# A change to a kernel

A Trainium2 kernel in raw Bass. Each change is traced through the code before it is run; then its result is given, and at the end why.

## The inputs

From the reference program:

~~~python
kernel_name = 'mk_metaformer_d2_conv_nchw128_r2_895375'
~~~

The reference program's inputs, by name, type and shape:

~~~text
x: float32 [8, 64, 112, 112]
L0_conv_wq: float32 [32, 64]
L0_conv_wk: float32 [32, 64]
L0_conv_wv: float32 [32, 64]
L0_conv_wo: float32 [64, 32]
L0_conv_bn_gamma: float32 [64]
L0_conv_bn_beta: float32 [64]
L0_conv_bn_mean: float32 [64]
L0_conv_bn_var: float32 [64]
L0_ffn_router_w: float32 [64, 8]
L0_ffn_router_b: float32 [8]
L0_ffn_expert_w: float32 [8, 64, 64]
L0_ffn_expert_b: float32 [8, 64]
L1_conv_pos: float32 [1, 64, 8, 8]
L1_conv_W_in: float32 [64, 256]
L1_conv_conv_w: float32 [128, 4]
L1_conv_conv_b: float32 [128]
L1_conv_W_xproj: float32 [128, 36]
L1_conv_W_dt: float32 [4, 128]
L1_conv_b_dt: float32 [128]
L1_conv_A_log: float32 [128, 16]
L1_conv_Dp: float32 [128]
L1_conv_W_out: float32 [128, 64]
L1_ffn_gate_w: float32 [32, 64]
L1_ffn_gate_b: float32 [32]
L1_ffn_weight1: float32 [32, 65, 256]
L1_ffn_weight2: float32 [32, 257, 64]
~~~

## The kernel

This version passes the check below. Parts that the changes do not touch are left out, as marked.

~~~python
from contextlib import ExitStack
import concourse.bass as bass
from concourse import mybir
F32 = mybir.dt.float32
BF16 = mybir.dt.bfloat16
U32 = mybir.dt.uint32
ALU = mybir.AluOpType
ACT = mybir.ActivationFunctionType
AX = mybir.AxisListType
P = 128
C = 64
WIN = 7
WT = WIN * WIN
WP = 64
NE = 8
WS = 8
ST = WS * WS
CONV = 4
NS = 16
RK = 4
DI = 128
EC = 32
HID = 256
TOPK = 8
BANK = 512
SLOTS = 2
RESET = 1.0e15
BIG = 1.0e30
UNIT = 16
TILES = 2 * UNIT
RA = 4
RH = 8
RC = 8
SMALL = 17
TAKEN = -3.0e38
def banks(n):
    return [(a, min(a + BANK, n)) for a in range(0, n, BANK)]
def program(nc, x, wq, wk, wv, wo, gamma, beta, mean, var, router_w, router_b, expert_w, expert_b,
            pos, w_in, conv_w, conv_b, w_xproj, w_dt, b_dt, a_log, d_skip, w_out,
            gate_w, gate_b, weight1, weight2, out, x2, x3, logits, tokens):
    B, _, H, W = x.shape
    HW = H * W
    NP = B // 2
    TA = WIN * W
    NWA = W // WIN
    SA = H // WIN
    TB = WS * W
    NWB = W // WS
    SB = H // WS
    NCH = TB // P
    def pairs(t):
        return t.rearrange("(k i) c h w -> k (i c) (h w)", i=2)
    x_v, out_v = pairs(x), pairs(out)
    with ExitStack() as top:
        def sbuf(name, shape, dt=F32, on=top):
            return on.enter_context(nc.sbuf_tensor(name, shape, dt))
        def psum(name, shape, dt=F32, on=top):
            return on.enter_context(nc.psum_tensor(name, shape, dt))
        phase_sems = []
        def new_sem(name, turn=0):
            handle = nc.alloc_semaphore(name=name)
            phase_sems.append(handle)
            if turn:
                nc.sync.sem_inc(handle, turn)
            return handle
        def end_phase():
            nc.clear_and_free_semaphores(phase_sems)
            phase_sems.clear()
            nc.all_engine_barrier()
        def new_sems(name, n=SLOTS, turn=0):
            return [new_sem(f"{name}{i}", turn) for i in range(n)]
        ident = sbuf("ident", [P, P])
        center = sbuf("center", [P, P])
# ... lines 74 to 101 left out
        w_exp = sbuf("w_exp", [P, NE // 2, C], on=own)
        b_exp = sbuf("b_exp", [2 * NE, P], on=own)
        with ExitStack() as st:
# ... lines 105 to 120 left out
            acts = new_sem("setup_acts")
            prods = new_sem("setup_prods")
            dves = new_sem("setup_dves")
            loads = []
            for i in range(2):
                c0 = C * i
                loads += [
                    (wq2[:, i, :], wq), (wv2[:, i, :], wv),
                    (w_router[c0:c0 + C, NE * i:NE * i + NE], router_w),
                    (w_exp[c0:c0 + C, :, :], expert_w.rearrange("(p e) d c -> e d p c", e=2)[i]),
                    (pos_t[c0:c0 + C, :], pos.rearrange("a c h w -> (a c) (h w)")),
                    (w_in_t[c0:c0 + C, :], w_in),
                    (w_gate[c0:c0 + C, EC * i:EC * i + EC], gate_w.rearrange("e c -> c e")),
                    (b_gate[EC * i:EC * i + EC, :], gate_b.rearrange("(e a) -> e a", a=1)),
                ]
                loads.append((b_exp[NE * i:NE * i + NE, c0:c0 + C], expert_b))
            for n, v in enumerate((gamma, beta, mean, var)):
                loads.append((bn_row[:, n, :], v.partition_broadcast(P)))
            for b in range(4):
                for m in range(4):
                    loads.append((decay[:, b, m:m + 1], a_log.rearrange("(b j) (m n) -> b m j n", j=32, n=4)[b, m]))
            loads += [
                (wk_t[:, :], wk), (wo_t[:, :], wo.rearrange("o m -> m o")),
                (b_router[:, :], router_b.partition_broadcast(P)),
                (taps[:, :, :].rearrange("p d k -> p (d k)"), conv_w.rearrange("d k -> (d k)").partition_broadcast(P)),
                (conv_bias[:, :], conv_b.rearrange("(c a) -> c a", a=1)),
                (wx2[:, 0:2 * NS], w_xproj[:, RK:]), (wx2[:, 2 * NS:], w_xproj[:, RK:]), (wx4[:, :], w_xproj[:, 0:RK].rearrange("d r -> r d")),
                (wdt[:, :], w_dt), (dt_bias[:, :], b_dt.rearrange("(c a) -> c a", a=1)),
                (skip_col[:, :], d_skip.rearrange("(c a) -> c a", a=1)),
                (w_out_t[:, :], w_out),
            ]
            with nc.Block() as block:
                @block.sync
                def _(sp):
                    sp.wait_ge(zeroed, 7)
                    for dst, src in loads:
                        with nc.allow_non_contiguous_dma(reason="small weights, once"):
                            sp.dma_start(dst, src).then_inc(loaded, 16)
                    sp.wait_ge(loaded, 16 * len(loads))
                @block.gpsimd
                def _(pool):
                    g = nc.gpsimd
                    n = [0]
                    def link(ins):
                        n[0] += 1
                        ins.then_inc(masks, 1)
                        pool.wait_ge(masks, n[0])
                    def mark(t, pattern, base=0):
                        link(g.affine_select(out=t, in_=t, compare_op=ALU.not_equal, fill=1.0, base=base,
                                             pattern=pattern, channel_multiplier=1))
# ... lines 171 to 181 left out
                def _(act):
                    act.wait_ge(zeroed, 10)
                    act.wait_ge(loaded, 16 * len(loads))
                    nc.scalar.activation(inv_row[:], bn_row[:, 3, :], ACT.Ln, bias=eps_bn[:]).then_inc(acts, 1)
                    act.wait_ge(acts, 1)
                    nc.scalar.activation(inv_row[:], inv_row[:], ACT.Exp, scale=-0.5).then_inc(acts, 1)
                    nc.scalar.activation(decay[:], decay[:], ACT.Exp).then_inc(acts, 1)
                @block.tensor
                def _(pe):
                    pe.wait_ge(loaded, 16 * len(loads))
                    nc.tensor.matmul(pq[:, 0:C], wq2[:].rearrange("m i c -> m (i c)"), wk_t[:],
                                     start=True, stop=True).then_inc(prods, 1)
                    nc.tensor.matmul(pv[:, 0:C], wv2[:].rearrange("m i c -> m (i c)"), wo_t[:],
                                     start=True, stop=True).then_inc(prods, 1)
                    nc.tensor.matmul(pd[:, 0:DI], wx4[:], wdt[:], start=True, stop=True).then_inc(prods, 1)
                @block.vector
                def _(dve):
# ... lines 199 to 209 left out
                    def link(ins):
                        n[0] += 1
                        ins.then_inc(dves, 1)
                        dve.wait_ge(dves, n[0])
# ... lines 214 to 232 left out
        def phase_a():
            HALF = SA // SLOTS
            with ExitStack() as st:
                def sb(name, shape, dt=F32):
                    return [sbuf(f"{name}{i}", shape, dt, st) for i in range(SLOTS)]
# ... lines 238 to 246 left out
                x1 = sb("a_x1", [P, TA])
# ... lines 248 to 258 left out
                gates_d = nc.dram_tensor("d_gates", [SLOTS, 2 * NE, TA], F32, kind="Internal").ap()
                pa = [psum(f"a_pa{i}", [P, 2 * BANK], F32, st) for i in range(SLOTS)]
                pb = [psum(f"a_pb{i}", [P, 2 * BANK], F32, st) for i in range(SLOTS)]
                def sems(name, turn=1):
                    return new_sems("a_" + name, SLOTS, turn)
                pads_zero = new_sem("a_pads")
                x_loaded, stored = sems("loaded", 16), sems("stored", 16)
                xc_ready, sq_ready, var_ready, ln_ready, rstd_ready = (sems(n) for n in ("xc", "sq", "var", "ln", "rstd"))
                xw_ready = sems("xw", 2)
                t_ready, ts_ready, score_ready, max_ready, sub_ready, exp_ready, sum_ready, rec_ready, prob_ready = (
                    sems(n) for n in ("t", "ts", "score", "max", "sub", "exp", "sum", "rec", "prob"))
                tr_ready, pt_ready, v_ready, vw_ready, o_ready, x1_ready = (
                    sems(n) for n in ("tr", "pt", "v", "vw", "o", "x1"))
                xc2_ready, sq2_ready, var2_ready, ln2_ready, rstd2_ready, xn_ready = (
                    sems(n) for n in ("xc2_", "sq2_", "var2_", "ln2_", "rstd2_", "xn"))
                rout_ready, expl_ready, gtr_ready, gt_ready = (sems(n) for n in ("rout", "expl", "gtr", "gt"))
                small = sems("small", SMALL)
                xg_ready, copied, gates_stored = sems("xg", NE), sems("copied", 32), sems("gst", 16)
                gate_in = new_sems("a_gatein", NE, 16)
                acc_ready, res_ready = sems("acc"), sems("res")
                nc.all_engine_barrier()
                def win(t):
                    return t[:].rearrange("p (r w c) -> p r w c", r=WIN, c=WIN)
                def by_win(t):
                    return t[:, :, 0:WT].rearrange("p w (r c) -> p r w c", r=WIN)
                T = NP * HALF
                def halves(eng, half):
                    half(0, 1, None, None)
                    with eng.Fori(1, T) as it:
                        half(1, it, 0, it)
                        half(0, it + 1, 1, it)
                    half(1, T, 0, T)
                    half(None, None, 1, T)
                with nc.Block() as block:
                    @block.sync
                    def _(sp):
                        def load(s, k, j, it):
                            sp.wait_ge(x1_ready[s], it)
                            sp.dma_start(xt[s][:], x_v[k, :, bass.ds((j * SLOTS + s) * TA, TA)]).then_inc(x_loaded[s], 16)
                        def store(s, it):
                            sp.wait_ge(res_ready[s], it + 1)
                            sp.dma_start(x2[:, bass.ds(((it - 1) * SLOTS + s) * TA, TA)], res[s][:]).then_inc(stored[s], 16)
                        def copies(s, it):
                            sp.wait_ge(xn_ready[s], it + 1)
                            for i in range(2):
                                src = xn[s][C * i:C * i + C, :]
                                for e in range(2):
                                    sp.dma_start(xd[2 * s + i][C * e:C * e + C, :], src).then_inc(copied[s], 16)
                        def gates(m, im):
                            own_no, other_no = 16 * im + 16, im + m
                            if not isinstance(im, int):
                                own_no, other_no = sp.snap(own_no), sp.snap(other_no)
                            sp.wait_ge(gt_ready[m], im + 1)
                            sp.dma_start(gates_d[m], gt[m][:]).then_inc(gates_stored[m], 16)
                            sp.wait_ge(acc_ready[1 - m], other_no)
                            sp.wait_ge(gates_stored[m], own_no)
                            for x in range(NE):
                                r0 = NE * (x % 2) + 2 * (x // 2)
                                src = gates_d[m, r0:r0 + 2, :].unsqueeze(1).broadcast_to([2, C, TA])
                                sp.dma_start(xg[x][:], src).then_inc(gate_in[x], 16)
                        load(0, 0, 0, 1)
                        load(1, 0, 0, 1)
                        load(0, 0, 1, 2)
                        copies(0, 1)
                        gates(0, 1)
                        load(1, 0, 1, 2)
                        copies(1, 1)
                        store(0, 1)
# ... lines 327 to 346 left out
                            sp.wait_ge(stored[s], 16 * (T + 1))
                    @block.gpsimd
                    def _(pool):
                        for s in range(SLOTS):
                            nc.gpsimd.memset(xw[s][:], 0.0).then_inc(pads_zero, 1)
                            nc.gpsimd.memset(pr[s][:], 0.0).then_inc(pads_zero, 1)
                        def half(s, it, m, im):
                            if m is None:
                                return
                            pool.wait_ge(copied[m], 64 * im + 32)
                            for x in range(NE):
                                pool.wait_ge(gate_in[x], 32 * im + 16 * m)
                                nc.gpsimd.tensor_tensor(xg[x][:], xd[2 * m + x % 2][:], xg[x][:], ALU.mult).then_inc(xg_ready[m], 1)
                        halves(pool, half)
                    @block.scalar
                    def _(act):
                        a = nc.scalar.activation
                        def half(s, it, m, im):
                            if m is not None:
                                act.wait_ge(small[m], SMALL * im + 3)
                                a(ex[m][:], lg[m][:], ACT.Exp).then_inc(expl_ready[m], 1)
                            if s is not None:
                                act.wait_ge(xc_ready[s], it + 1)
                                a(sq[s][:], pa[s][:, 0:TA], ACT.Square).then_inc(sq_ready[s], 1)
                                act.wait_ge(var_ready[s], it + 1)
                                a(sq[s][:], pb[s][:, 0:TA], ACT.Ln, bias=eps_6[:]).then_inc(ln_ready[s], 1)
                                act.wait_ge(ln_ready[s], it + 1)
                                a(sq[s][:], sq[s][:], ACT.Exp, scale=-0.5).then_inc(rstd_ready[s], 1)
                            if m is not None:
                                act.wait_ge(gtr_ready[m], im + 1)
                                a(gt[m][:].rearrange("g (r w) -> g r w", r=WIN),
                                  pb[m][0:2 * NE, 0:WIN * P].rearrange("g (r w) -> g r w", r=WIN)[:, :, 0:W], ACT.Copy).then_inc(gt_ready[m], 1)
                            if s is not None:
                                act.wait_ge(t_ready[s], it + 1)
                                a(ts[s][:].rearrange("p w t -> p (w t)"), pb[s][:, 0:NWA * WP], ACT.Copy).then_inc(ts_ready[s], 1)
                                act.wait_ge(sub_ready[s], it + 1)
                                a(pr[s][:, :, 0:WT], pr[s][:, :, 0:WT], ACT.Exp).then_inc(exp_ready[s], 1)
                                act.wait_ge(tr_ready[s], it + 1)
                                a(pt[s][:].rearrange("p w t -> p (w t)"), pb[s][:, 0:NWA * WP], ACT.Copy).then_inc(pt_ready[s], 1)
                                act.wait_ge(xc2_ready[s], it + 1)
                                a(sq[s][:], pa[s][:, 0:TA], ACT.Square).then_inc(sq2_ready[s], 1)
                                act.wait_ge(var2_ready[s], it + 1)
                                a(sq[s][:], pb[s][:, 0:TA], ACT.Ln, bias=eps_bn[:]).then_inc(ln2_ready[s], 1)
                                act.wait_ge(ln2_ready[s], it + 1)
                                a(sq[s][:], sq[s][:], ACT.Exp, scale=-0.5).then_inc(rstd2_ready[s], 1)
# ... lines 392 to 395 left out
                    def _(dve):
# ... lines 397 to 399 left out
                        bias = b_router[0:W, :].unsqueeze(1).broadcast_to(shape)
                        def half(s, it, m, im):
                            if s is not None:
                                score = pa[s][:].rearrange("p (w t) -> p w t", t=WP)[:, :, 0:WT]
# ... lines 404 to 406 left out
                            def chain(n):
                                dve.wait_ge(small[m], SMALL * im + n)
                            if m is not None:
                                dve.wait_ge(rout_ready[m], im + 1)
                                v.tensor_tensor(lg[m][:], pa[m][0:W, 0:2 * WIN * NE].rearrange("p (r e) -> p r e", e=NE), bias,
                                                ALU.add).then_inc(small[m], 1)
# ... lines 413 to 421 left out
                                v.tensor_tensor(o1[m][:], cd[m][:], wide, ALU.is_equal).then_inc(small[m], 1)
                                dve.wait_ge(expl_ready[m], im + 1)
                                chain(6)
                                v.scalar_tensor_tensor(lg[m][:], o1[m][:], -BIG, lg[m][:], ALU.mult, ALU.add).then_inc(small[m], 1)
# ... lines 426 to 451 left out
                            if s is not None:
# ... lines 453 to 463 left out
                                v.tensor_tensor(vw[s][:], pa[s][:, 0:NWA * WP].rearrange("p (w t) -> p w t", t=P),
                                                shift[:].unsqueeze(1).broadcast_to([P, NWA // 2, P]), ALU.add).then_inc(vw_ready[s], 1)
                                dve.wait_ge(o_ready[s], it + 1)
                                v.tensor_tensor(win(x1[s]), by_win(pb[s][:].rearrange("p (w t) -> p w t", t=WP)), win(xt[s]),
                                                ALU.add).then_inc(x1_ready[s], 1)
                                dve.wait_ge(rstd2_ready[s], it + 1)
                                v.tensor_tensor(xn[s][:], pa[s][:, 0:TA], sq[s][:], ALU.mult).then_inc(xn_ready[s], 1)
                            if m is not None:
                                dve.wait_ge(acc_ready[m], im + 1)
                                dve.wait_ge(stored[m], 16 * im)
                                v.tensor_tensor(res[m][:], pa[m][:, 0:TA], x1[m][:], ALU.add).then_inc(res_ready[m], 1)
                        dve.wait_ge(pads_zero, 2 * SLOTS)
                        halves(dve, half)
                    @block.tensor
                    def _(pe):
                        mm = nc.tensor.matmul
                        def strip(dst, weight, src):
                            for a, b in banks(TA):
                                last = mm(dst[:, a:b], weight, src[:, a:b], start=True, stop=True)
                            return last
                        def half(s, it, m, im):
                            def experts(pair):
                                pe.wait_ge(xg_ready[m], NE * im + 2 * pair + 2)
                                for a, b in banks(TA):
                                    for i in range(2):
                                        mm(pa[m][C * i:C * i + C, a:b], w_exp[:, pair, :], xg[2 * pair + i][:, a:b],
                                           start=(pair == 0), stop=False)
                            if s is not None:
                                pe.wait_ge(x_loaded[s], 16 * it + 16)
                                pe.wait_ge(res_ready[s], it)
                                strip(pa[s], center[:], xt[s]).then_inc(xc_ready[s], 1)
                                pe.wait_ge(sq_ready[s], it + 1)
                                strip(pb[s], average[:], sq[s]).then_inc(var_ready[s], 1)
                            if m is not None:
                                pe.wait_ge(small[m], SMALL * im + SMALL)
                                for r in range(WIN):
                                    last = mm(pb[m][0:2 * NE, r * P:r * P + W], o1[m][:, 2 * r:2 * r + 2, :].rearrange("p i e -> p (i e)"),
                                              ident[0:W, 0:W], start=True, stop=True)
                                last.then_inc(gtr_ready[m], 1)
                            if s is not None:
                                pe.wait_ge(xw_ready[s], 2 * it + 2)
                                for a, b in banks(NWA * WP):
                                    last = mm(pb[s][:, a:b], w_qk[:], xw[s][:].rearrange("p w t -> p (w t)")[:, a:b],
                                              start=True, stop=True)
                                last.then_inc(t_ready[s], 1)
                                pe.wait_ge(pads_zero, 2 * SLOTS)
                                pe.wait_ge(ts_ready[s], it + 1)
                                for w in range(NWA):
                                    for i in range(2):
                                        r = slice(C * i, C * i + C)
                                        last = mm(pa[s][r, w * WP:w * WP + WT], ts[s][r, w, :], xw[s][r, w, 0:WT],
                                                  start=True, stop=True)
                                last.then_inc(score_ready[s], 1)
                            if m is not None:
                                experts(0)
# ... lines 519 to 538 left out
                                    for i in range(2):
                                        last = mm(pb[s][C * i:C * i + C, w * WP:w * WP + WT], vw[s][h, q, C * i:C * i + C],
                                                  pt[s][h, q, WP * i:WP * i + WT], start=True, stop=True)
                                last.then_inc(o_ready[s], 1)
                            if m is not None:
                                experts(2)
                            if s is not None:
                                pe.wait_ge(x1_ready[s], it + 1)
                                strip(pa[s], center[:], x1[s]).then_inc(xc2_ready[s], 1)
                                pe.wait_ge(sq2_ready[s], it + 1)
                                strip(pb[s], average[:], sq[s]).then_inc(var2_ready[s], 1)
                            if m is not None:
                                pe.wait_ge(gt_ready[m], im + 1)
                                experts(3)
                                for a, b in banks(TA):
                                    last = mm(pa[m][:, a:b], b_exp[:], gt[m][:, a:b], start=False, stop=True)
                                last.then_inc(acc_ready[m], 1)
                            if s is not None:
                                pe.wait_ge(xn_ready[s], it + 1)
                                for r in range(WIN):
                                    last = mm(pa[s][0:W, r * 2 * NE:(r + 1) * 2 * NE], xn[s][:, r * W:(r + 1) * W], w_router[:],
                                              start=True, stop=True)
                                last.then_inc(rout_ready[s], 1)
                        pe.wait_ge(pads_zero, 2 * SLOTS)
                        halves(pe, half)
        def phase_b():
            N = NP * SB
            HH = UNIT
            START = ("xc", "var", "conv", "z", "pre", "xp")
            EVEN = ("xc", "var", "conv", "pre", "xp", "z", "out")
            ODD = ("xc2", "var2", "conv", "pre", "xp", "z", "lgp", "tok")
            FINAL = ("out", "xc2", "var2", "lgp", "tok")
            NEXT = ("conv", "pre", "xp", "z")
            FIRST_TURN = [(0, n) for n in EVEN if n != "out"] + [(1, n) for n in NEXT]
            TURN = [(0, n) for n in EVEN] + [(1, n) for n in ODD]
            LAST_TURN = [(0, n) for n in NEXT + ("out",)] + [(1, n) for n in ("xc2", "var2", "lgp", "tok")]
            MIDDLE, FIRST, ALMOST, LAST = "middle", "first", "almost", "last"
            HALF = TB // 2
            SL = NWB * (CONV - 1 + ST)
            assert N >= 4
            def spot(i, name, it, kind):
                if kind == FIRST:
                    return len(START) + FIRST_TURN.index((i, name))
                if kind == LAST:
                    return len(START) + len(FIRST_TURN) + len(TURN) * (N - 2) + LAST_TURN.index((i, name))
                return len(TURN) * it + (len(START) + len(FIRST_TURN) - 2 * len(TURN) + TURN.index((i, name)))
            def spot_final(name):
                return len(START) + len(FIRST_TURN) + len(TURN) * (N - 2) + len(LAST_TURN) + FINAL.index(name)
            rows_d = nc.dram_tensor("d_rows", [2, 2 * NS, TB], F32, kind="Internal").ap()
            dt_d = nc.dram_tensor("d_dt", [2, P, TB], F32, kind="Internal").ap()
            dtu_d = nc.dram_tensor("d_dtu", [2, P, TB], F32, kind="Internal").ap()
            with ExitStack() as st:
                def sb(name, shape, dt=F32):
                    return sbuf("b_" + name, shape, dt, st)
                def ring(name, n):
                    return [sb(f"{name}{i}", [P, TB]) for i in range(n)]
                def sem(name, turn=1):
                    return new_sem("b_" + name, turn)
                def sems(name, n=2, turn=1):
                    return [sem(f"{name}{i}", turn) for i in range(n)]
                xt = sb("x", [P, TB])
# ... lines 600 to 635 left out
                pb_done, bt_spread, folded = (sem(n, 8) for n in ("pb", "spread", "fold"))
                sq2_ready, rstd2_ready, xl_ready = (sem(n) for n in ("sq2", "rstd2", "xl"))
                nc.all_engine_barrier()
                def win(t):
                    return t[:, 0:TB].rearrange("p (r w c) -> p r w c", r=WS, c=WS)
                def seqs(t):
                    return t[:, 0:TB].rearrange("p (w r c) -> p r w c", r=WS, c=WS)
                def half(t, k):
                    return t[:, HALF * k:HALF * k + HALF]
                def bank(t, k):
                    return t[:, BANK * k:BANK * k + HALF]
                def steps(t):
                    return t.rearrange("p (w t) -> p w t", t=ST)[:, :, 1:ST]
                tokens_v = tokens.rearrange("(i r p) c -> i p r c", i=2, p=P)
                def unit_no(i, it):
                    return it * 2 + i
                def tile_no(i, t, it):
                    return it * TILES + (UNIT * i + t + 1)
                def row_no(i, row, it):
                    return it * 8 + (4 * i + row + 1)
                def half_no(i, t, k, it):
                    return it * (2 * TILES) + (2 * UNIT * i + 2 * t + k + 1)
                def b_no(i, t, it):
                    return it * (TILES - 8) + ((UNIT - 4) * i + t - t // 4)
                def turns(unit):
                    def run(eng):
                        for i in range(2):
                            unit(i, 1, FIRST)
                        with eng.Fori(2, N - 1) as it:
                            for i in range(2):
                                unit(i, it, MIDDLE)
                        for it, kind in ((N - 1, ALMOST), (N, LAST)):
                            for i in range(2):
                                unit(i, it, kind)
                    return run
                with nc.Block() as block:
                    @block.sync
                    def _(sp):
                        def load_dts(b, par):
                            src = dt_d[par, 32 * b:32 * b + 32, :].unsqueeze(1).broadcast_to([32, 4, TB])
                            sp.dma_start(dts[b][:], src).then_inc(dts_in[b], 16)
                        def load_dus(b, par):
                            src = dtu_d[par, 32 * b:32 * b + 32, :].unsqueeze(1).broadcast_to([32, 4, TB])
                            sp.dma_start(dus[b][:], src).then_inc(dus_in[b], 16)
                        def load_bt(m, par):
                            src = rows_d[par, 4 * m:4 * m + 4, :].unsqueeze(0).broadcast_to([32, 4, TB])
                            sp.dma_start(bt[m % 2][:], src).then_inc(bt_in[m % 2], 16)
                        def load_ct(m, par):
                            src = rows_d[par, NS + 4 * m:NS + 4 * m + 4, :].unsqueeze(0).broadcast_to([32, 4, TB])
                            sp.dma_start(ct[m % 2][:], src).then_inc(ct_in[m % 2], 16)
                        def shift_seq(o):
                            sp.wait_ge(seq_ready, 2 * o + 1)
                            for i in range(2):
                                flat = seq[i][:].rearrange("p w t -> p (w t)")
                                sp.dma_start(flat[C * (1 - i):C * (1 - i) + C, 0:SL - 2],
                                             flat[C * i:C * i + C, 2:SL]).then_inc(shifted, 16)
                        def store_rows(par):
                            sp.dma_start(rows_d[par, :, :], rows[par][0:2 * NS, :]).then_inc(rows_stored[par], 16)
                        def store_dt(par, o):
                            sp.wait_ge(dt_ready, o)
                            sp.dma_start(dt_d[par, :, :], dtb[:]).then_inc(dt_stored[par], 16)
                        def store_dtu(par, o):
                            sp.wait_ge(dtu_ready, o)
                            sp.dma_start(dtu_d[par, :, :], soft[:]).then_inc(dtu_stored[par], 16)
                        def store_tokens(p):
                            for i in range(2):
                                sp.dma_start(tokens_v[i, :, bass.ds(p * NCH, NCH), :],
                                             tok[:].rearrange("p (n i c) -> p n i c", i=2, c=C)[:, :, i, :]).then_inc(tok_stored, 16)
                        def unit(i, it, kind):
# ... lines 705 to 709 left out
                            if i == 1 and kind in (FIRST, MIDDLE):
                                sp.dma_start(xt[:], x2[:, bass.ds((it + 1) * TB, TB)]).then_inc(x_loaded, 16)
                            if i == 0 and kind != FIRST:
                                sp.dma_start(xr[:], x2[:, bass.ds((it - 2) * TB, TB)]).then_inc(xr_loaded, 16)
# ... lines 714 to 751 left out
                            if i == 1 and kind != FIRST:
# ... lines 753 to 755 left out
                                store_tokens(it - 2)
                        sp.dma_start(xt[:], x2[:, 0:TB]).then_inc(x_loaded, 16)
                        sp.wait_ge(made, START.index("xc") + 2)
                        sp.dma_start(xt[:], x2[:, TB:2 * TB]).then_inc(x_loaded, 16)
                        shift_seq(1)
                        store_dt(0, 2)
# ... lines 762 to 784 left out
                    @block.gpsimd
                    def _(pool):
                        def products(j, o):
                            pool.wait_ge(l_ready, o)
                            nc.gpsimd.tensor_tensor(dtb[:], dtb[:], soft[:], ALU.add).then_inc(dt_ready, 1)
                            pool.wait_ge(dt_ready, o)
                            nc.gpsimd.tensor_tensor(soft[:], dtb[:], u[j][:], ALU.mult).then_inc(dtu_ready, 1)
                        def norm(c, o):
                            pool.wait_ge(rstd_ready, o + 1)
                            pool.wait_ge(moved, c + 2)
                            nc.gpsimd.tensor_tensor(xc[:], xc[:], sq[:], ALU.mult).then_inc(xn_ready, 1)
                        def final_norm(c, q):
                            pool.wait_ge(rstd2_ready, q + 1)
                            pool.wait_ge(moved, c + 2)
                            nc.gpsimd.tensor_tensor(xl[:], xl[:], sq2[:], ALU.mult).then_inc(xl_ready, 1)
                        def sequences(c, o, last):
                            pool.wait_ge(xn_ready, o + 1)
                            if c is not None:
                                pool.wait_ge(made, c + 2)
                                pool.wait_ge(hc_done, last)
                            for i in range(2):
                                q = slice(C * i, C * i + C)
                                if i:
                                    pool.wait_ge(seq_ready, 2 * o)
                                nc.gpsimd.tensor_tensor(seq[i][q, :, CONV - 1:].rearrange("p w (r c) -> p r w c", c=WS), win(xc)[q],
                                                        pos_t[q].rearrange("p (r c) -> p r c", c=WS).unsqueeze(2).broadcast_to([C, WS, NWB, WS]),
                                                        ALU.add).then_inc(seq_ready, 1)
                            pool.wait_ge(seq_ready, 2 * o + 1)
                        def inputs(i, m, it):
                            if m == 0:
                                pool.wait_ge(dus_in[0], 16 * unit_no(i, it))
                            pool.wait_ge(bt_in[m % 2], it * 64 + (32 * i + 16 * (m // 2)))
                            pool.wait_ge(folded, row_no(i, m, it) - 4)
                            nc.gpsimd.tensor_tensor(hh[4 * m][:], dus[0][:], bt[m % 2][:], ALU.mult).then_inc(pb_done, 1)
                        def unit(i, it, kind):
                            more = not (kind == LAST and i == 1)
                            for t in range(UNIT):
# ... lines 822 to 825 left out
                                if t % 4 == 0:
                                    pool.wait_ge(ct_in[t // 4 % 2], it * 64 + (32 * i + 16 * (t // 8)))
                                pool.wait_ge(h_done, half_no(i, t, 1, it))
                                nc.gpsimd.tensor_tensor(hh[t][:], hh[t][:], ct[t // 4 % 2][:], ALU.mult).then_inc(hc_done, 1)
# ... lines 830 to 850 left out
                        def move(c, dst, func=ACT.Copy, rows=P, **more):
                            act.wait_ge(made, c + 2)
                            a(dst, ww[0:rows, 0:TB], func, **more).then_inc(moved, 1)
                        def softplus_start(c):
                            act.wait_ge(made, c + 2)
                            a(soft[:], ww[:, 0:TB], ACT.Abs, bias=dt_bias[:]).then_inc(abs_ready, 1)
                            a(dtb[:], ww[:, 0:TB], ACT.Relu, bias=dt_bias[:]).then_inc(moved, 1)
                        def softplus_end(o):
                            act.wait_ge(abs_ready, o)
                            a(soft[:], soft[:], ACT.Exp, scale=-1.0).then_inc(e_ready, 1)
                            act.wait_ge(e_ready, o)
                            a(soft[:], soft[:], ACT.Ln, bias=one_col[:]).then_inc(l_ready, 1)
                        def norm_start(c, o):
                            act.wait_ge(seq_ready, 2 * o - 1)
                            act.wait_ge(made, c + 2)
                            a(sq[:], ww[:, 0:TB], ACT.Square).then_inc(sq_ready, 1)
                            a(xc[:], ww[:, 0:TB], ACT.Copy).then_inc(moved, 1)
                        def norm_end(c):
                            act.wait_ge(made, c + 2)
                            a(sq[:], ww[:, 0:TB], ACT.Ln, bias=eps_6[:]).then_inc(moved, 1)
                            act.wait_ge(moved, c + 2)
                            a(sq[:], sq[:], ACT.Exp, scale=-0.5).then_inc(rstd_ready, 1)
                        def final_start(c, o):
                            act.wait_ge(xl_ready, o)
                            act.wait_ge(made, c + 2)
                            a(sq2[:], ww[:, 0:TB], ACT.Square).then_inc(sq2_ready, 1)
                            a(xl[:], ww[:, 0:TB], ACT.Copy).then_inc(moved, 1)
                        def final_end(c):
                            act.wait_ge(made, c + 2)
                            a(sq2[:], ww[:, 0:TB], ACT.Ln, bias=eps_bn[:]).then_inc(moved, 1)
                            act.wait_ge(moved, c + 2)
                            a(sq2[:], sq2[:], ACT.Exp, scale=-0.5).then_inc(rstd2_ready, 1)
                        def silus(i, it, kind, o):
                            if kind == LAST and i == 1:
                                act.wait_ge(moved, spot(0, "z", it, kind) + 2)
                            else:
                                c = spot(i, "conv", it, kind)
                                act.wait_ge(skip_ready, o - 1)
                                move(c, u[1 - i][:], ACT.Silu, bias=conv_bias[:])
                                act.wait_ge(moved, c + 1)
                            a(gate[i][:], gate[i][:], ACT.Silu).then_inc(gate_ready, 1)
                            nc.scalar.preload_act_table_set("natural_log_exp_and_others")
# ... lines 893 to 953 left out
                        def inputs(t, i, it):
                            if t < 4:
                                dve.wait_ge(dus_in[t], 16 * unit_no(i, it))
                            if t % 4 == 1:
                                dve.wait_ge(bt_spread, row_no(i, t // 4, it))
                                dve.wait_ge(folded, row_no(i, t // 4, it) - 4)
                            v.tensor_tensor(hh[t][:], dus[t % 4][:], bb[:, 0:TB], ALU.mult).then_inc(b_done, 1)
                        def scan(t, i, it):
                            if t % 4:
                                dve.wait_ge(b_done, b_no(i, t, it))
                            else:
                                dve.wait_ge(pb_done, row_no(i, t // 4, it))
                            for k in range(2):
                                dve.wait_ge(a_done, half_no(i, t, k, it))
                                v.tensor_tensor_scan(half(hh[t], k), bank(aa, k), half(hh[t], k), 0.0,
                                                     ALU.mult, ALU.add).then_inc(h_done, 1)
                        def scan_before(t, i, it):
                            if t:
                                scan(t - 1, i, it)
                            elif i:
                                scan(UNIT - 1, 0, it)
                            else:
                                scan(UNIT - 1, 1, it - 1)
                        def gated(j, row, o):
                            dve.wait_ge(folded, row)
                            dve.wait_ge(gate_ready, o)
                            v.tensor_tensor(yz[j][:], yy[:, 0:TB], gate[j][:], ALU.mult).then_inc(yz_ready, 1)
                        def residual(c, q):
                            dve.wait_ge(made, c + 2)
                            dve.wait_ge(x3_stored, 16 * q)
                            dve.wait_ge(xr_loaded, 16 * q)
                            v.tensor_tensor(win(x3s), seqs(ww), win(xr), ALU.add).then_inc(moved, 1)
                        def unit(i, it, kind):
                            for t in range(UNIT):
                                if t % 4:
                                    inputs(t, i, it)
                                if not (kind == FIRST and i == 0 and t == 0):
                                    scan_before(t, i, it)
                                if t == 5 and not (kind == FIRST and i == 0):
                                    gated(1 - i, row_no(i, 0, it) - 1, unit_no(i, it) - 1)
                                if t == 14 and i == 0 and kind != FIRST:
                                    residual(spot(0, "out", it, kind), it - 1)
# ... lines 996 to 1003 left out
                        def strip(c, weight, src, rows=slice(0, P)):
                            pe.wait_ge(moved, c + 1)
                            for lo, hi in banks(TB):
                                last = mm(ww[rows, lo:hi], weight, src[:, lo:hi], start=True, stop=True)
                            last.then_inc(made, 1)
                        def windows(c, src, weights, shifts):
                            pe.wait_ge(moved, c + 1)
                            for lo, hi in banks(TB):
                                for n, (weight, shift) in enumerate(zip(weights, shifts)):
                                    last = mm(ww[:, lo:hi], weight, src[:, lo // ST:hi // ST, shift:shift + ST],
                                              start=(n == 0), stop=(n == len(weights) - 1))
                            last.then_inc(made, 1)
                        def conv(c, i, o):
                            pe.wait_ge(shifted, 32 * o)
                            windows(c, seq[i], [w_conv[:, i, k, :] for k in range(CONV // 2)], range(CONV // 2))
                        def gate_in(c, i):
                            windows(c, seq[i], [w_z[:, i, :]], [CONV - 1])
                        def norm_start(c, o):
                            pe.wait_ge(x_loaded, 16 * o)
                            strip(c, center[:], xt)
                        def norm_end(c, o):
                            pe.wait_ge(sq_ready, o + 1)
                            strip(c, average[:], sq)
                        def skip_start(i, o):
                            pe.wait_ge(yz_ready, o - 1)
                            for lo, hi in banks(TB):
                                last = mm(yy[:, lo:hi], skip[:], u[i][:, lo:hi], start=True, stop=False)
                            last.then_inc(skip_ready, 1)
                        def spread_row(row, i, it):
                            pe.wait_ge(b_done, b_no(i, 4 * row - 1, it) if row else b_no(i, UNIT - 1, it) - (UNIT - 4))
                            for k, (lo, hi) in enumerate(banks(TB)):
                                q = slice(2 * NS * k, 2 * NS * k + NS)
                                last = mm(bb[:, lo:hi], spread_b[q, row, :], rows[i][q, lo:hi], start=True, stop=True)
                            last.then_inc(bt_spread, 1)
                        def fold_row(row, done):
                            pe.wait_ge(hc_done, done)
                            for lo, hi in banks(TB):
                                for b in range(4):
                                    last = mm(yy[32 * b:32 * b + 32, lo:hi], fold[:], hh[4 * row + b][:, lo:hi],
                                              start=False, stop=(row == 3))
                            last.then_inc(folded, 1)
                        def out_proj(c, o):
                            pe.wait_ge(yz_ready, o)
                            pe.wait_ge(moved, c + 1)
                            for lo, hi in banks(TB):
                                for i in range(2):
                                    last = mm(ww[C * i:C * i + C, lo:hi], w_out_t[:], yz[i][:, lo:hi], start=True, stop=True)
                            last.then_inc(made, 1)
                        def final_start(c):
                            strip(c, center[:], x3s)
                        def final_end(c, q):
                            pe.wait_ge(sq2_ready, q + 1)
                            strip(c, average[:], sq2)
                        def final_products(c, q):
                            pe.wait_ge(xl_ready, q + 1)
                            strip(c, w_gate[:], xl, rows=slice(0, 2 * EC))
                        def transposes(c):
                            pe.wait_ge(moved, c + 1)
                            for n in range(NCH):
                                last = nc.tensor.transpose(ww[:, n * P:(n + 1) * P], xl[:, n * P:(n + 1) * P], ident[:])
                            last.then_inc(made, 1)
# ... lines 1065 to 1117 left out
        def phase_c():
            IMG = min(4, B)
            R = IMG * EC
            CK = TB if HW // TB % 2 == 0 else TB // 2
            NK = HW // CK
            with ExitStack() as st:
                def sb(name, shape, dt=F32):
                    return sbuf("c_" + name, shape, dt, st)
                def sem(name, turn=0):
                    return new_sem("c_" + name, turn)
# ... lines 1128 to 1162 left out
                DV = 6 + TOPK
# ... lines 1164 to 1199 left out
                        def _(pool):
                            pool.wait_ge(idx_ready, tile + 1)
                            for n in range(TOPK):
                                nc.gpsimd.indirect_dma_start(out=rows[:, n, :], out_offset=None, in_=tokens,
                                                             in_offset=bass.IndirectOffsetOnAxis(ap=idx[:, n:n + 1], axis=0)).then_inc(gathered, 16)
                        @block.scalar
                        def _(act):
                            a = nc.scalar.activation
                            act.wait_ge(neg_ready, tile + 1)
                            a(gt[:], lt[:], ACT.Exp, bias=neg[:], accum_out=tot[:]).then_inc(exp_ready, 1)
                            a(p8[:], top[:], ACT.Exp, bias=neg[:]).then_inc(e8_ready, 1)
                            act.wait_ge(h_ready, tile + 1)
                            a(hid[:].rearrange("p e b -> p (e b)"), ph[:, 0:2 * EC * IMG], ACT.Gelu).then_inc(gelu_ready, 1)
# ... lines 1213 to 1227 left out
                            def link(ins):
                                n[0] += 1
                                ins.then_inc(chain, 1)
                                dve.wait_ge(chain, n[0])
# ... lines 1232 to 1302 left out
_INS = ['x', 'L0_conv_wq', 'L0_conv_wk', 'L0_conv_wv', 'L0_conv_wo', 'L0_conv_bn_gamma', 'L0_conv_bn_beta',
# ... lines 1304 to 1307 left out
def kernel(**inputs):
# ... lines 1309 to 1313 left out
    args = [nc.dram_tensor(f"in_{name}", arrays[f"in_{name}"].shape, F32, kind="ExternalInput").ap() for name in _INS]
    b, c, h, w = arrays["in_x"].shape
    out = nc.dram_tensor("out", [b, c, h, w], F32, kind="ExternalOutput").ap()
    x2 = nc.dram_tensor("x2", [2 * c, b // 2 * h * w], F32, kind="Internal").ap()
    x3 = nc.dram_tensor("x3", [2 * c, b // 2 * h * w], F32, kind="Internal").ap()
    logits = nc.dram_tensor("logits", [2 * EC, b // 2 * h * w], F32, kind="Internal").ap()
    tokens = nc.dram_tensor("tokens", [b * h * w, C], F32, kind="Internal").ap()
# ... lines 1321 to 1324 left out
~~~

## The check

Each version is built for the chip and then run in the instruction-level simulator with its race detector on. The run must end, and the outputs must be finite and agree with the reference within bounds. A version can fail by a data race, a semaphore race, a deadlock, NaN or inf, wrong values, a read of memory that it has not written, or a refusal by the build. The simulator fills memory that was never written with NaN and refuses most reads of bytes that still belong to an earlier tile.

## Change 1, to the kernel above

~~~diff
--- before.py
+++ after.py
@@ -127,7 +127,6 @@
                 loads += [
                     (wq2[:, i, :], wq), (wv2[:, i, :], wv),
                     (w_router[c0:c0 + C, NE * i:NE * i + NE], router_w),
-                    (w_exp[c0:c0 + C, :, :], expert_w.rearrange("(p e) d c -> e d p c", e=2)[i]),
                     (pos_t[c0:c0 + C, :], pos.rearrange("a c h w -> (a c) (h w)")),
                     (w_in_t[c0:c0 + C, :], w_in),
                     (w_gate[c0:c0 + C, EC * i:EC * i + EC], gate_w.rearrange("e c -> c e")),
@@ -140,6 +139,8 @@
                 for m in range(4):
                     loads.append((decay[:, b, m:m + 1], a_log.rearrange("(b j) (m n) -> b m j n", j=32, n=4)[b, m]))
             loads += [
+                (w_exp[:, 0, :], expert_w[0:2].rearrange("e d c -> d e c")), (w_exp[:, 1, :], expert_w[2:4].rearrange("e d c -> d e c")),
+                (w_exp[:, 2, :], expert_w[4:6].rearrange("e d c -> d e c")), (w_exp[:, 3, :], expert_w[6:8].rearrange("e d c -> d e c")),
                 (wk_t[:, :], wk), (wo_t[:, :], wo.rearrange("o m -> m o")),
                 (b_router[:, :], router_b.partition_broadcast(P)),
                 (taps[:, :, :].rearrange("p d k -> p (d k)"), conv_w.rearrange("d k -> (d k)").partition_broadcast(P)),
@@ -273,7 +274,7 @@
                     sems(n) for n in ("xc2_", "sq2_", "var2_", "ln2_", "rstd2_", "xn"))
                 rout_ready, expl_ready, gtr_ready, gt_ready = (sems(n) for n in ("rout", "expl", "gtr", "gt"))
                 small = sems("small", SMALL)
-                xg_ready, copied, gates_stored = sems("xg", NE), sems("copied", 32), sems("gst", 16)
+                xg_ready, copied, gates_stored = sems("xg", NE), sems("copied", 16), sems("gst", 16)
                 gate_in = new_sems("a_gatein", NE, 16)
                 acc_ready, res_ready = sems("acc"), sems("res")
                 nc.all_engine_barrier()
@@ -302,8 +303,7 @@
                             sp.wait_ge(xn_ready[s], it + 1)
                             for i in range(2):
                                 src = xn[s][C * i:C * i + C, :]
-                                for e in range(2):
-                                    sp.dma_start(xd[2 * s + i][C * e:C * e + C, :], src).then_inc(copied[s], 16)
+                                sp.dma_start(xd[2 * s + i][:], src.unsqueeze(1).broadcast_to([C, 2, TA])).then_inc(copied[s], 16)
                         def gates(m, im):
                             own_no, other_no = 16 * im + 16, im + m
                             if not isinstance(im, int):
@@ -314,7 +314,7 @@
                             sp.wait_ge(gates_stored[m], own_no)
                             for x in range(NE):
                                 r0 = NE * (x % 2) + 2 * (x // 2)
-                                src = gates_d[m, r0:r0 + 2, :].unsqueeze(1).broadcast_to([2, C, TA])
+                                src = gates_d[m, r0:r0 + 2, :].unsqueeze(0).broadcast_to([C, 2, TA])
                                 sp.dma_start(xg[x][:], src).then_inc(gate_in[x], 16)
                         load(0, 0, 0, 1)
                         load(1, 0, 0, 1)
@@ -353,7 +353,7 @@
                         def half(s, it, m, im):
                             if m is None:
                                 return
-                            pool.wait_ge(copied[m], 64 * im + 32)
+                            pool.wait_ge(copied[m], 32 * im + 16)
                             for x in range(NE):
                                 pool.wait_ge(gate_in[x], 32 * im + 16 * m)
                                 nc.gpsimd.tensor_tensor(xg[x][:], xd[2 * m + x % 2][:], xg[x][:], ALU.mult).then_inc(xg_ready[m], 1)
@@ -482,6 +482,10 @@
                                 last = mm(dst[:, a:b], weight, src[:, a:b], start=True, stop=True)
                             return last
                         def half(s, it, m, im):
+                            def warm(n):
+                                if s is not None and m is not None:
+                                    for _ in range(n):
+                                        mm(pb[m][:, 0:BANK], center[:], xt[s][:, 0:BANK], start=True, stop=True)
                             def experts(pair):
                                 pe.wait_ge(xg_ready[m], NE * im + 2 * pair + 2)
                                 for a, b in banks(TA):
@@ -500,12 +504,15 @@
                                     last = mm(pb[m][0:2 * NE, r * P:r * P + W], o1[m][:, 2 * r:2 * r + 2, :].rearrange("p i e -> p (i e)"),
                                               ident[0:W, 0:W], start=True, stop=True)
                                 last.then_inc(gtr_ready[m], 1)
+                                pe.wait_ge(gt_ready[m], im + 1)
+                            warm(2)
                             if s is not None:
                                 pe.wait_ge(xw_ready[s], 2 * it + 2)
                                 for a, b in banks(NWA * WP):
                                     last = mm(pb[s][:, a:b], w_qk[:], xw[s][:].rearrange("p w t -> p (w t)")[:, a:b],
                                               start=True, stop=True)
                                 last.then_inc(t_ready[s], 1)
+                                warm(1)
                                 pe.wait_ge(pads_zero, 2 * SLOTS)
                                 pe.wait_ge(ts_ready[s], it + 1)
                                 for w in range(NWA):
@@ -545,14 +552,16 @@
                             if s is not None:
                                 pe.wait_ge(x1_ready[s], it + 1)
                                 strip(pa[s], center[:], x1[s]).then_inc(xc2_ready[s], 1)
+                            if m is not None:
+                                experts(3)
+                            if s is not None:
                                 pe.wait_ge(sq2_ready[s], it + 1)
                                 strip(pb[s], average[:], sq[s]).then_inc(var2_ready[s], 1)
                             if m is not None:
-                                pe.wait_ge(gt_ready[m], im + 1)
-                                experts(3)
                                 for a, b in banks(TA):
                                     last = mm(pa[m][:, a:b], b_exp[:], gt[m][:, a:b], start=False, stop=True)
                                 last.then_inc(acc_ready[m], 1)
+                            warm(1)
                             if s is not None:
                                 pe.wait_ge(xn_ready[s], it + 1)
                                 for r in range(WIN):
~~~

### Trace

1. Hunks in order.
 - Setup loads: the two per-image `w_exp[c0:c0 + C, :, :]` loads go.
 - Setup loads: four come in, one per pair, `w_exp[:, n, :]` from `expert_w[2n:2n+2]` as "d e c".
 - Semaphores: `copied` starts at 16, not 32.
 - `copies`: one broadcast DMA per image i into `xd[2 * s + i][:]`, not two.
 - `gates`: the broadcast source becomes `[C, 2, TA]`, not `[2, C, TA]`.
 - Pool: the wait on `copied[m]` becomes `32 * im + 16`.
 - PE: new `warm(n)`, which writes `pb[m][:, 0:BANK]` and reads `center` and `xt[s][:, 0:BANK]`.
 - PE: `pe.wait_ge(gt_ready[m], im + 1)` moves up behind the gate transposes; `warm(2)` follows, and `warm(1)` follows t.
 - PE: `experts(3)` moves ahead of the `sq2_ready` wait; a last `warm(1)` follows `acc_ready`.

2. Layout. The new w_exp source order is d outer, e inner, so partition 2d+e of pair n holds row d of expert 2n+e. `src.unsqueeze(1).broadcast_to([C, 2, TA])` puts xn row C*i+d on partitions 2d and 2d+1. `unsqueeze(0).broadcast_to([C, 2, TA])` puts gate r0+e on partition 2d+e. For x = 2*pair+i, r0 = 8*i + 2*pair, which is expert 2*pair of image i. The contraction over 128 partitions sums d and e with matching indices in w_exp, xd and xg. `b_exp` and `gt` keep the e-major rows they had and meet only each other. The sum is the same as before.

3. Are the new operands legal for DMA? The SBUF source steps partitions in dim 0 only, then has step 0 with count 2, then a contiguous TA run. The Trainium skill's SBUF page lets dim 0 alone pick partitions, which holds here, and its DMA page allows a source to repeat. Each destination element is named once. A 3-D source into a 2-D tile already occurs in `load_dts`. The w_exp loads sit inside `allow_non_contiguous_dma`, and the four together write all 128 partitions of all four pairs. Waits use `len(loads)`, which grows by 2 on both sides. Nothing is left unwritten.

4. `copied` by hand. Start 16; two DMAs of 16 each trip give 48 after trip 1, 80 after trip 2, 16+32T at the end. The pool waits for 48 at im=1, 80 at im=2 and 32T+16 at T. Each is the full total, so both DMAs must have landed. Lines 327 to 346 of sp are left out; no printed line besides these uses `copied`.

5. Could the earlier `gt_ready` wait block PE for ever? ACT order in a half is ex[m], Square, Ln, Exp for s, then the `gtr_ready` wait and the gt copy. Square needs `xc_ready`, Ln needs `var_ready`, and PE has issued both before the gate transposes. `gtr_ready` is posted by the matmul just before the wait. ACT therefore reaches gt with nothing later from PE. The later wait that was removed asked for the same value, im+1, and the semaphore only grows, so `b_exp` times gt is still covered.

6. Does `warm` harm pb[m]? The last reader of pb[m] from its own s-half is the Ln for `ln2_ready`; the gate transposes then write it, and ACT's gt copy reads it. `warm(2)` comes after `gt_ready[m] >= im + 1`, so that read is finished. The next user of pb[m] is PE itself in the next half, `strip(pb[s], average[:], sq[s])`, with start=True. The DVE lines 426 to 451 are partly left out; printed lines for m read pa[m] only. The bank is 512 fp32 wide, one bank, legal.

7. `experts(3)` ahead of var2: it writes pa[m], while var2 writes pb[s] and xc2 writes pa[s]; these are separate tensors. ACT's Square of pa[s] touches none of them. `xg_ready[m] >= NE*im + 8` comes from the pool, fed by `gate_in`, and that from `gates`, which waits on gt, `acc_ready[1-m]` of an earlier turn and its own store. No cycle appears on the printed prologue: `gates(0, 1)` needs `acc_ready[1] >= 1`, met by the starting turn.

8. Is `xt[s]` still this turn's tile at each `warm`? Take half(1, 1, 0, 1): s=1, it=1, m=0. PE has waited `x_loaded[1] >= 32`. `warm(2)` and the first `warm(1)` stand ahead of the score and o matmuls. DVE's x1 waits `o_ready[1] >= 2`, which PE posts later, so `x1_ready[1]` is still 1 while these three read xt[1]. The load of the next tile, `load(1, 0, 1, 2)`, waits `x1_ready[1] >= 2`. Those reads precede it, by PE's in-order matmuls and the o increment.

9. The last `warm(1)` stands after `last.then_inc(acc_ready[m], 1)`. Earlier in the same half PE has passed `pe.wait_ge(x1_ready[s], it + 1)`, so `x1_ready[1]` is already 2. The matmul reads `xt[1][:, 0:512]`. In sp the printed order is `gates(0, 1)` and then `load(1, 0, 1, 2)`. Does anything in `gates(0, 1)` hold that load behind the warm matmul? It waits `gt_ready[0] >= 2`, `acc_ready[1] >= 1` (the starting value) and `gates_stored[0] >= 32`. None is posted after the warm matmul, and the warm matmul posts nothing. `load` itself waits only `x1_ready[1] >= 2`, raised when DVE finished reading xt[1]. So the load may write all of xt[1] while PE reads its first 512 columns.

10. Does another edge order them the other way, load before read? PE's only wait on `x_loaded[1]` for the new tile (48) is in half(1, 2, ...), a later half. The warm matmul therefore has no edge to the DMA in either direction. In the passing code the last reader of xt[s] was the x1 add on DVE, exactly what the load waits for; the new PE reader was not added to that wait. Between x1 and this warm lie xc2, experts(3), the sq2, var2 and b_exp work, while the DMA starts soon after x1; overlap in time is likely as well.

11. Other halves: with s=0, m=1 in the Fori body the same warm reads xt[0], and `load(0, ...)` waits only `x1_ready[0]`; the loop's sp order is left out, but the printed prologue already gives the pair. The result of the warm product is never used, so values alone would not show it.

12. Weighing. Layout, counts, gt order and pb[m] close. The unordered pair is the PE read of `xt[1][:, 0:512]` by the final `warm(1)` in half(1, 1, 0, 1) and the DMA write of `load(1, 0, 1, 2)`. It exists on every schedule, in the first turn, before any output. The forecast is a data race on xt in SBUF.

Verdict before the run: it fails with a data race (chance of passing: 4 in 100).

### Result

The version failed with a data race.

~~~text
RaceCondition: Single-core race (core 0)
READ(a_x1) without proper synchronization with prior op WRITE(a_x1) that updates a_loaded1 to 48, but this READ only waited on a_loaded1 >= 32 since its last clear or decrement (11 increments before that are not counted). The prior op is SDMA packets on HWDGE queue of SP (qSPDynamicHW) engines 0,1,2,3,4,5,6,7,8,9,10,11,12,13,14,15 (#66 on engine 0).
Prior Instruction I-365 :  SP DMACopy wait:S[a_x11]>=2 out=[dt.float32@a_x1_set:[[784, 128], [1, 784]]] in=[dt.float32@in_x_set+2352:[[12544, 128], [1, 784]]] queue=qSPDynamicHW mode=Copy oob_is_err=True cce_op=AluOpType.bypass single_packet=False ant_dge_precooked=True  update:S[a_loaded1]+=16
Current Instruction I-1529 :  PE Matmult out=[dt.float32@a_pb0_set:[[1024, 128], [1, 512]]] in=[dt.float32@a_x1_set:[[784, 128], [1, 512]], dt.float32@center_set:[[128, 128], [1, 128]]] start_tensor_calc=True stop_tensor_calc=True tile_size=(128, 128) tile_position=(0, 0) 
~~~

## Trying a fix

Steps 8 to 10 found it. `a_x1` is `xt[1]`; I-1529 is the `warm(1)` behind `acc_ready[m]`, writing `pb[0]`. I-365 waits `a_x11 >= 2`, which is `x1_ready[1]`, and brings `a_loaded1` to 48; PE waited for 32. That warm needs a tile the load never overwrites: `x1[s]`.

~~~diff
--- before.py
+++ after.py
@@ -483,8 +483,8 @@
                             return last
                         def half(s, it, m, im):
-                            def warm(n):
+                            def warm(n, src=xt):
                                 if s is not None and m is not None:
                                     for _ in range(n):
-                                        mm(pb[m][:, 0:BANK], center[:], xt[s][:, 0:BANK], start=True, stop=True)
+                                        mm(pb[m][:, 0:BANK], center[:], src[s][:, 0:BANK], start=True, stop=True)
                             def experts(pair):
                                 pe.wait_ge(xg_ready[m], NE * im + 2 * pair + 2)
@@ -562,5 +562,5 @@
                                     last = mm(pa[m][:, a:b], b_exp[:], gt[m][:, a:b], start=False, stop=True)
                                 last.then_inc(acc_ready[m], 1)
-                            warm(1)
+                            warm(1, x1)
                             if s is not None:
                                 pe.wait_ge(xn_ready[s], it + 1)
~~~

PE has already passed `x1_ready[s] >= it + 1`, so `x1[s]` is written. DVE overwrites it only after `o_ready[s]` of the next turn, which PE posts behind this warm matmul. The three earlier warm products keep `xt[s]` and precede `o_ready[s]`, hence the load. No count or allocation changes. The remaining risk is a fault that the race hid, in the left-out sp order or around `pb[m]`; the printed edges show none. Chance of passing: 90 in 100.

The patched version passed the check.

The pass confirms that the last warm call was the failing read: the other three products still read `xt[s]`. It also shows that no second fault was hidden in the simulator. The patched version was not run on a chip. The patch cures the fault and adds no wait. It gives up only the operand `xt[s]` of that product. Delaying `load` behind that matmul would also order the two.

## Why change 1 failed

The deciding rule comes from the code and the message: a slot's refill must be ordered behind every engine's last read of it.

Before the change, PE's own reads of `xt[s]`, in `strip(pa[s], center[:], xt[s])`, stood ahead of the matmuls that raise `o_ready[s]`. DVE waits for that count before the add that raises `x1_ready[s]`, so the load's one wait covered both engines.

By the printed code a chip's outputs are unharmed: nothing printed reads the warm product, and the next `strip(pb[s], average[:], sq[s])` overwrites `pb` with `start=True`. The load itself lands intact.

On a chip. Only the checker objects to this; by the code and the pages no harm to the result on a chip follows (not run).

The trace in hindsight. The forecast was right. Step 9 decided it, naming `load(1, 0, 1, 2)` against the last warm; step 10's missing wait for 48 matches the message. Step 2 is false in "e-major rows they had": `b_exp[NE * i:NE * i + NE, ...]` and `r0 = NE * (x % 2) + ...` put image i outermost, rows 8i + e. It is also false in "meet only each other": `sp.dma_start(gates_d[m], gt[m][:])` sends gt's rows to the gate fetches too. The conclusion stands. Step 1 is false in "per-image": in the removed w_exp loads the index `[i]` picks the expert e within each pair, not an image. Step 6 is false in "partly left out": lines 426 to 451 are left out whole. Step 7 is false in "touches none of them": ACT's Square reads `pa[s]`, which xc2 writes; what matters is that it does not touch `pa[m]`. The patched version passes with the layout, `copied` counts, early `gt_ready` wait and moved `experts(3)` of steps 2 to 7 unchanged, so those doubts close in the simulator. Steps 4, 6 and 11 touched left-out lines and said so; the pair in step 11 on `xt[0]` was not reported.

To carry over. When a read of a buffer that is refilled is added, check its place against the semaphore its refill waits on: a read after the engine has passed that same wait is not covered by it.
